# A change to a kernel

A Trainium2 kernel in Tile for eight cores. Each change is traced through the code before it is run; then its result is given, and at the end why.

## The inputs

From the reference program:

~~~python
kernel_name = 'mk_xattn_ffn_d1_seqx_r8_2f834d'
~~~

The reference program's inputs, by name, type and shape, before any split over the cores:

~~~text
x: bfloat16 [32, 128, 128]
ctx_1024: bfloat16 [32, 128, 128]
L0_xattn_wq_w: bfloat16 [16, 128, 8]
L0_xattn_wq_b: bfloat16 [16, 8]
L0_xattn_wk_w: bfloat16 [16, 128, 8]
L0_xattn_wk_b: bfloat16 [16, 8]
L0_xattn_wv_w: bfloat16 [16, 128, 8]
L0_xattn_wv_b: bfloat16 [16, 8]
L0_xattn_wo_w: bfloat16 [128, 128]
L0_xattn_wo_b: bfloat16 [128]
L0_ffn_norm_w: bfloat16 [128]
L0_ffn_w1: bfloat16 [512, 128]
L0_ffn_w3: bfloat16 [512, 128]
L0_ffn_w2: bfloat16 [128, 512]
L0_ffn_gate_w: bfloat16 [8, 128]
L0_ffn_a1: bfloat16 [8, 16, 128]
L0_ffn_b1: bfloat16 [8, 512, 16]
L0_ffn_a3: bfloat16 [8, 16, 128]
L0_ffn_b3: bfloat16 [8, 512, 16]
L0_ffn_a2: bfloat16 [8, 16, 512]
L0_ffn_b2: bfloat16 [8, 128, 16]
~~~

## The kernel

This version passes the check below.

~~~python
from contextlib import ExitStack
import concourse.bass as bass
from concourse import libnrt, mybir
BF = mybir.dt.bfloat16
F16 = mybir.dt.float16
F32 = mybir.dt.float32
I32 = mybir.dt.int32
U32 = mybir.dt.uint32
ALU = mybir.AluOpType
ACT = mybir.ActivationFunctionType
AX = mybir.AxisListType
GS = 256.0
CORES = ("core_a", "core_b", "hbm")
def input_shard_spec():
    return {
        "x": (CORES, None, None),
        "ctx_1024": (CORES, None, None),
    }
def kernel(tc, ins, outs):
    nc = tc.nc
    out = outs[0]
    I = {k: v[:] for k, v in ins.items()}
    PS = bass.MemoryType.PSUM
    V, S, T, P = nc.vector, nc.scalar, nc.tensor, nc.gpsimd
    with (
        tc.tile_pool(name="sb", bufs=1) as sb,
        tc.tile_pool(name="ps", bufs=7, space=PS) as ps,
        tc.tile_pool(name="acc", bufs=1, space=PS) as acc,
        ExitStack() as stack,
    ):
        def st(shape, dt, name):
            return sb.tile(shape, dt, name=name)
        def pt(shape, dt, name):
            return ps.tile(shape, dt, name=name, tag="r")
        def mm(o, lhsT, rhs, first=True):
            T.matmul(o, lhsT=lhsT, rhs=rhs, start=first, stop=True, skip_group_check=not first)
        def dma(eng, name, shape, src, dst=None):
            t = st(shape, BF, name)
            eng.dma_start(out=t[:] if dst is None else dst(t[:]), in_=src)
            return t
        every = st([128, 8, 2, 256], BF, "every")
        oview = out[:].rearrange("b s d -> (b s) d").rearrange("(r g p i) d -> g p r (i d)", r=8, g=2, i=2)
        with tc.manual_schedule():
            consts = constants(nc, I, st, dma)
            tcc = stack.enter_context(tc.collective(replica_groups=[list(range(8))], shared_outs=[every[:]], sems=2))
            mine = body(nc, I, st, pt, mm, dma, acc, sb, consts)
            for arm in tc.SwitchCoreId([mybir.EngineType.Pool, mybir.EngineType.SP], n=256):
                r = arm.logical % 8
                phys = [libnrt.logical_to_physical_core_id(arm.logical - r + k, arm.node_id_4) for k in range(8)]
                if r:
                    pa = libnrt.PhysicalAddress.from_phys(phys[0], node_id=arm.node_id_4)
                    for g in range(2):
                        tcc.remote_dma(
                            every[:, r, g],
                            mine[g][:],
                            remote_sem=tcc.sems[g],
                            pid=pa.pnc,
                            routing_id=pa.rid,
                            dma_engine_mask=libnrt.get_dma_mask_from_physical(arm.pa.phys, phys[0]),
                        )
                else:
                    tcc.wait_entry_barrier(synchronizes=[every[:]])
                    total = sum(bin(libnrt.get_dma_mask_from_physical(phys[k], phys[0])).count("1") for k in range(1, 8))
                    for g in range(2):
                        nc.sync.dma_start(out=oview[g][:, 0], in_=mine[g][:])
                        tcc.wait_inc(tcc.sems[g], total, acquire=[every[:]])
                        nc.sync.dma_start(out=oview[g][:, 1:8], in_=every[:, 1:8, g])
def constants(nc, I, st, dma):
    V, S, T, P = nc.vector, nc.scalar, nc.tensor, nc.gpsimd
    SP = nc.sync
    pair = "(g p i) d -> p g (i d)"
    flat = lambda t: t.rearrange("p g i d -> p g (i d)")
    S.preload_act_table_set("natural_log_exp_and_others")
    xs = dma(SP, "xs", [128, 2, 2, 128], I["x"].rearrange("b s d -> (b s) d").rearrange(pair, g=2, i=2), flat)
    ctx = dma(S, "ctx", [128, 2, 2, 128], I["ctx_1024"].rearrange("b s d -> (b s) d").rearrange(pair, g=2, i=2), flat)
    wn = st([48, 1024], BF, "wn")
    SP.dma_start(out=wn[0:16], in_=I["L0_xattn_wk_w"].rearrange("h d k -> h (d k)"))
    P.dma_start(out=wn[16:32], in_=I["L0_xattn_wv_w"].rearrange("h d k -> h (d k)"))
    P.dma_start(out=wn[32:48], in_=I["L0_xattn_wq_w"].rearrange("h d k -> h (d k)"))
    warm = st([128, 512], BF, "warm")
    V.memset(warm[:], 0.0)
    row0 = st([128, 128], BF, "row0")
    V.memset(row0[:], 0.0)
    V.memset(row0[0:1], 1.0)
    bkv = st([128, 256], BF, "bkv")
    V.memset(bkv[:], 0.0)
    SP.dma_start(out=bkv[0:1, 0:128], in_=I["L0_xattn_wk_b"].rearrange("h k -> (h k)").unsqueeze(0))
    S.dma_start(out=bkv[0:1, 128:256], in_=I["L0_xattn_wv_b"].rearrange("h k -> (h k)").unsqueeze(0))
    bq = dma(SP, "bq", [128, 1], I["L0_xattn_wq_b"].rearrange("h k -> (h k)").unsqueeze(1))
    sixteenth = st([1, 128], BF, "sixteenth")
    V.memset(sixteenth[:], 1.0 / 16)
    eps1 = st([128, 1], F32, "eps1")
    V.memset(eps1[:], 1e-5)
    eps2 = st([128, 1], F32, "eps2")
    V.memset(eps2[:], 1e-11)
    ident = st([128, 128], BF, "ident")
    P.memset(ident[:], 1.0)
    P.affine_select(out=ident[:], in_=ident[:], pattern=[[-1, 128]], compare_op=ALU.is_equal, fill=0.0, base=0, channel_multiplier=1)
    gmask = st([128, 16, 8], F32, "gmask")
    P.memset(gmask[:], 8.0 ** -0.5 / GS)
    pidx = st([128, 1], I32, "pidx")
    P.iota(pidx[:], pattern=[[0, 1]], base=0, channel_multiplier=1)
    P.affine_select(out=gmask[:], in_=gmask[:], pattern=[[-8, 16], [0, 8]], compare_op=ALU.is_ge, fill=0.0, base=0, channel_multiplier=1)
    P.affine_select(out=gmask[:], in_=gmask[:], pattern=[[8, 16], [0, 8]], compare_op=ALU.is_ge, fill=0.0, base=7, channel_multiplier=-1)
    return xs, ctx, wn, bq, bkv, warm, row0, sixteenth, eps1, eps2, ident, gmask, pidx
def body(nc, I, st, pt, mm, dma, acc, sb, consts):
    V, S, T, P = nc.vector, nc.scalar, nc.tensor, nc.gpsimd
    SP = nc.sync
    xs, ctx, wn, bq, bkv, warm, row0, sixteenth, eps1, eps2, ident, gmask, pidx = consts
    def fill(n, cols=512, p=None):
        if n == 0:
            return
        p = pt([128, 512], F32, "warm_p") if p is None else p
        for _ in range(n):
            mm(p[:, 0:cols], warm[:, 0:128], warm[:, 0:cols])
    fill(5)
    fill(1, 256)
    ecr = lambda t: t.rearrange("p e c r -> p e (c r)")
    dpc = lambda t: t.rearrange("d p c -> d (p c)")
    b1n = dma(SP, "b1n", [128, 8, 4, 16], I["L0_ffn_b1"].rearrange("e (p c) r -> p e (c r)", c=4), ecr)
    b3n = dma(SP, "b3n", [128, 8, 4, 16], I["L0_ffn_b3"].rearrange("e (p c) r -> p e (c r)", c=4), ecr)
    w2n = dma(P, "w2n", [128, 128, 4], I["L0_ffn_w2"], dpc)
    a2n = dma(P, "a2n", [128, 128, 4], I["L0_ffn_a2"].rearrange("e r f -> (e r) f"), dpc)
    w1n = dma(SP, "w1n", [128, 4, 128], I["L0_ffn_w1"].rearrange("(p c) d -> p c d", c=4))
    w3n = dma(SP, "w3n", [128, 4, 128], I["L0_ffn_w3"].rearrange("(p c) d -> p c d", c=4))
    gaten = dma(SP, "gaten", [8, 128], I["L0_ffn_gate_w"])
    normw = dma(SP, "normw", [128, 1], I["L0_ffn_norm_w"].unsqueeze(1))
    won = dma(SP, "won", [128, 128], I["L0_xattn_wo_w"])
    bo = dma(SP, "bo", [1, 128], I["L0_xattn_wo_b"].unsqueeze(0))
    a1n = dma(SP, "a1n", [128, 128], I["L0_ffn_a1"].rearrange("e r d -> (e r) d"))
    a3n = dma(SP, "a3n", [128, 128], I["L0_ffn_a3"].rearrange("e r d -> (e r) d"))
    b1c = st([128, 4, 8, 16], BF, "b1c")
    P.tensor_copy(b1c[:], b1n[:].rearrange("p e c r -> p c e r"))
    block1 = st([128, 128], F16, "block1")
    P.tensor_scalar(out=block1[:], in0=gmask[:].rearrange("p h k -> p (h k)"), scalar1=0.0, scalar2=None, op0=ALU.is_gt)
    b3c = st([128, 4, 8, 16], BF, "b3c")
    P.tensor_copy(b3c[:], b3n[:].rearrange("p e c r -> p c e r"))
    b2n = dma(P, "b2n", [128, 8, 16], I["L0_ffn_b2"].rearrange("e d r -> d e r"))
    normf = st([128, 1], F32, "normf")
    P.tensor_copy(normf[:], normw[:])
    def norm_stats(src, name, between=None):
        stats = st([128, 2, 6], F32, name + "_st")
        mv = st([128, 2, 2], F32, name + "_mv")
        for b in range(2):
            V.bn_stats(out=stats[:, b], in_=src[:, b])
            if b == 0 and between is not None:
                between()
        for b in range(2):
            V.bn_aggr(out=mv[:, b], in_=stats[:, b])
        return mv
    def inv_std(mv, scale, bias, name):
        rs = st([128, 2], F32, name + "_rs")
        inv_std_ln(rs, mv, scale, bias)
        return inv_std_exp(rs)
    def inv_std_exp(rs):
        S.activation(rs[:], rs[:], ACT.Exp, scale=-0.5)
        return rs
    def inv_std_ln(rs, mv, scale, bias):
        S.activation(rs[:], mv[:, :, 1], ACT.Ln, scale=scale, bias=bias[:])
    def norm_one(dst, src, mv, rs, b):
        V.tensor_scalar(out=dst[:, b], in0=src[:, b], scalar1=mv[:, b, 0:1], scalar2=rs[:, b : b + 1], op0=ALU.subtract, op1=ALU.mult)
    def norm_apply(src, mv, rs, name):
        dst = st([128, 2, 128], F16, name)
        for b in range(2):
            norm_one(dst, src, mv, rs, b)
        return dst
    gm = gmask[:].rearrange("p h k -> p (h k)")
    Y0 = acc.tile([128, 2, 2, 128], F32, name="Y0")
    epart = st([128, 1], F32, "epart")
    mva = norm_stats(xs[:, 0], "ln1_0")
    mvb = norm_stats(xs[:, 1], "ln1_1")
    ctxT = st([128, 4, 128], BF, "ctxT")
    def ctx_mm(g):
        p = pt([128, 2, 128], BF, "ctx_p")
        for i in range(2):
            T.transpose(p[:, i], ctx[:, g, i], ident[:])
        return p
    ctx_p0 = ctx_mm(0)
    ctx_p1 = ctx_mm(1)
    wqkv_p = pt([128, 8, 48], BF, "wqkv_p")
    for k in range(8):
        T.transpose(wqkv_p[:, k], wn[:].rearrange("h (d k) -> h d k", k=8)[:, :, k], ident[0:48, 0:48])
    rsa = inv_std(mva, 1.0, eps1, "ln1_0")
    rsb = st([128, 2], F32, "ln1_1_rs")
    inv_std_ln(rsb, mvb, 1.0, eps1)
    S.copy(ctxT[:, 2:4], ctx_p1[:])
    V.tensor_copy(ctxT[:, 0:2], ctx_p0[:])
    y0 = norm_apply(xs[:, 0], mva, rsa, "y0")
    ident16 = st([128, 128], F16, "ident16")
    V.tensor_copy(ident16[:], ident[:])
    negid = st([128, 128], F16, "negid")
    V.tensor_scalar(out=negid[:], in0=ident[:], scalar1=-1.0 / GS, scalar2=None, op0=ALU.mult)
    center = st([128, 128], F16, "center")
    V.tensor_scalar(out=center[:], in0=ident[:], scalar1=-1.0 / 128, scalar2=None, op0=ALU.add)
    wqkv = st([128, 48, 8], BF, "wqkv")
    S.copy(wqkv[:, 0:32], wqkv_p[:, :, 0:32].rearrange("p k h -> p h k"))
    inv_std_exp(rsb)
    V.tensor_copy(wqkv[:, 32:48], wqkv_p[:, :, 32:48].rearrange("p k h -> p h k"))
    y1 = norm_apply(xs[:, 1], mvb, rsb, "y1")
    wkv2 = wqkv[:, 0:32].rearrange("p h k -> p (h k)")
    wq2 = wqkv[:, 32:48].rearrange("p h k -> p (h k)")
    kv = [st([128, 2, 256], F16, "kv%d" % g) for g in range(2)]
    kv_p = [None, None]
    yT = [st([128, 256], F16, "yT%d" % g) for g in range(2)]
    qT = [st([128, 128, 2], F16, "qT%d" % g) for g in range(2)]
    q_p = [None, None]
    def kv_bias(g):
        kv_p[g] = [pt([128, 256], F32, "kv_p") for _ in range(2)]
        for i in range(2):
            mm(kv_p[g][i][:], row0[:], bkv[:])
    def kv_mm(g):
        for i in range(2):
            mm(kv_p[g][i][:], ctxT[:, 2 * g + i], wkv2, False)
    def kv_evac(g):
        S.copy(kv[g][:, 0], kv_p[g][0][:])
        (V.tensor_copy if g == 0 else S.copy)(kv[g][:, 1], kv_p[g][1][:])
    def yT_mm(g, y):
        p = pt([128, 2, 128], F16, "yT_p")
        for i in range(2):
            T.transpose(p[:, i], y[:, i], ident16[:])
        return p
    def yT_evac(g, p):
        (S.copy if g == 0 else V.tensor_copy)(yT[g][:], p[:].rearrange("p i s -> p (i s)"))
    def q_mm(g):
        q_p[g] = pt([128, 2, 128], F32, "q_p")
        mm(q_p[g][:].rearrange("p i s -> p (i s)"), wq2, yT[g][:])
    def q_evac(g):
        S.activation(qT[g][:].rearrange("p s i -> p i s"), q_p[g][:], ACT.Identity, bias=bq[:])
    G = [st([128, 2, 128], F16, "G%d" % g) for g in range(2)]
    def g_mm(g, b):
        p = pt([128, 128], F32, "g_p")
        h = slice(64 * b, 64 * b + 64)
        for i in range(2):
            mm(p[:], kv[g][h, i, 0:128], kv[g][h, i, 128:256], i == 0)
        V.tensor_tensor(out=G[g][:, b], in0=p[:], in1=gm, op=ALU.mult)
    kv_bias(0)
    kv_mm(0)
    yT_p0 = yT_mm(0, y0)
    kv_evac(0)
    yT_evac(0, yT_p0)
    kv_bias(1)
    g_mm(0, 0)
    g_mm(0, 1)
    q_mm(0)
    q_evac(0)
    yT_p1 = yT_mm(1, y1)
    yT_evac(1, yT_p1)
    kv_mm(1)
    kv_evac(1)
    Y = [[Y0[:, 0], Y0[:, 1]], [None, None]]
    woT = st([128, 128], F16, "woT")
    gateT = st([128, 8], F16, "gateT")
    gateN = st([128, 8], F16, "gateN")
    a13T = st([128, 2, 128], BF, "a13T")
    b2T = st([128, 128], BF, "b2T")
    w13T = st([128, 2, 4, 128], BF, "w13T")
    b13T = st([128, 2, 4, 128], BF, "b13T")
    w2T = st([128, 4, 128], BF, "w2T")
    a2T = st([128, 4, 128], BF, "a2T")
    def logits(g):
        p = pt([128, 2, 128], F32, "l_p")
        q = qT[g][:].rearrange("p s i -> p (s i)")
        for b in range(2):
            mm(p[:, b], q[:, 128 * b : 128 * b + 128], G[g][:, b], b == 0)
        return p[:].rearrange("p b (h k) -> p (b h) k", k=8)
    def sub_max(g, l3):
        mx = st([128, 32], F32, "mx%d" % g)
        V.tensor_reduce(out=mx[:], in_=l3, axis=AX.X, op=ALU.max)
        d = st([128, 2, 128], F16, "d%d" % g)
        V.tensor_tensor(out=d[:].rearrange("p b (h k) -> p (b h) k", k=8), in0=l3, in1=mx[:].unsqueeze(2).broadcast_to([128, 32, 8]), op=ALU.subtract)
        return d
    def softmax_exp(g, d, p=None):
        p = pt([128, 2, 128], F32, "dT_p") if p is None else p
        for b in range(2):
            mm(p[:, b], d[:, b], ident16[:], b == 0)
        exT = st([128, 256], F16, "exT%d" % g)
        S.activation(exT[:], p[:].rearrange("p b s -> p (b s)"), ACT.Exp, scale=GS)
        return p, exT
    def softmax_den(e):
        den = pt([128, 256], F32, "den")
        mm(den[:], block1[:], e[1][:])
        return den
    def softmax_ln(g, den):
        lnd = st([128, 256], F16, "lnd%d" % g)
        S.activation(lnd[:], den[:], ACT.Ln)
        return lnd
    def softmax_norm(g, e, lnd):
        pf = e[0][:].rearrange("p b s -> p (b s)")
        mm(pf, negid[:], lnd[:], False)
        prT = st([128, 128, 2], F16, "prT%d" % g)
        S.activation(prT[:].rearrange("p s i -> p (s i)"), pf, ACT.Exp, scale=GS)
        return prT
    def base_x(g, j):
        mm(Y[g][j].rearrange("p i d -> p (i d)"), ident[:], xs[:, g].rearrange("p i d -> p (i d)"), g == 1 or j == 0)
    def attn_out(g, prT, j):
        for i in range(2):
            mm(Y[g][j][:, i], prT[:, :, i], woT[:], False)
    def transpose_t(g, t):
        p = pt([128, 2, 128], F16, "tT_p")
        for i in range(2):
            T.transpose(p[:, i], t[:, i], ident16[:])
        return st([128, 2, 128], F16, "tT%d" % g), p
    def evac_t(tp, i):
        V.tensor_scalar(out=tp[0][:, i], in0=tp[1][:, i], scalar1=normf[:], scalar2=None, op0=ALU.mult)
    def evac_t_act(tp):
        S.activation(tp[0][:], tp[1][:], ACT.Copy, scale=normf[:])
    def neg_mean(mv, rs):
        nm = st([128, 2], F32, "nm")
        V.scalar_tensor_tensor(out=nm[:], in0=mv[:, :, 0], scalar=-1.0, in1=rs[:], op0=ALU.mult, op1=ALU.mult)
        return nm
    def norm_apply_act(src, rs, nm, name):
        dst = st([128, 2, 128], F16, name)
        for b in range(2):
            S.activation(dst[:, b], src[:, b], ACT.Identity, scale=rs[:, b : b + 1], bias=nm[:, b : b + 1])
        return dst
    def gate_mm(g, tT, gl=None):
        gl = pt([128, 2, 8], F32, "gl_p") if gl is None else gl
        for i in range(2):
            mm(gl[:, i], tT[:, i * 128 : i * 128 + 128], gateT[:], i == 0)
        return gl
    def gate(g, gl):
        m8 = st([128, 2, 8], F32, "m8_%d" % g)
        i8 = st([128, 2, 8], U32, "i8_%d" % g)
        for i in range(2):
            V.max(out=m8[:, i], in_=gl[:, i])
        for i in range(2):
            V.max_index(out=i8[:, i], in_max=m8[:, i], in_values=gl[:, i])
        ib = st([128, 2, 2], BF, "ib%d" % g)
        V.tensor_copy(ib[:], i8[:, :, 0:2].rearrange("p i j -> p j i"))
        return m8, ib
    def mask_mm(ib, j, p=None):
        p = pt([128, 2, 128], BF, "ibc")[:] if p is None else p
        for i in range(2):
            T.transpose(p[:, i], ib[:, j, i : i + 1].broadcast_to([128, 128]), ident[:])
        return p
    M = [st([128, 2, 256], BF, "M%d" % g) for g in range(2)]
    D = [st([128, 256], BF, "D%d" % g) for g in range(2)]
    um = [st([128, 2, 2, 256], BF, "um%d" % g) for g in range(2)]
    def mask(g, p):
        V.tensor_scalar(out=M[g][:, 0], in0=p, scalar1=epart[:], scalar2=None, op0=ALU.is_equal)
    def mask_diff(g, p):
        V.scalar_tensor_tensor(out=D[g][:], in0=p, scalar=epart[:], in1=M[g][:, 0], op0=ALU.is_equal, op1=ALU.subtract)
    def mask_second(g):
        P.tensor_tensor(out=M[g][:, 1], in0=D[g][:], in1=M[g][:, 0], op=ALU.add)
    def lora_mm(g, tT):
        u_p = pt([128, 2, 256], F32, "u_p")
        for a in range(2):
            mm(u_p[:, a], a13T[:, a], tT, a == 0)
        return u_p
    def lora_evac(g, u_p):
        u = st([128, 2, 256], BF, "u%d" % g)
        S.copy(u[:], u_p[:])
        return u
    def lora_mask(g, u, j):
        m = M[g][:, 0] if j == 0 else D[g][:]
        if g == 0 or j == 0:
            V.tensor_tensor(out=um[g][:, j], in0=u[:], in1=m.unsqueeze(1).broadcast_to([128, 2, 256]), op=ALU.mult)
        else:
            for a in range(2):
                P.tensor_tensor(out=um[g][:, j, a], in0=u[:, a], in1=m, op=ALU.mult)
    wts = [None, None]
    def slot_diff(m8, rs, g):
        dm = st([128, 2], F32, "dm%d" % g)
        P.tensor_tensor(out=dm[:], in0=m8[:, :, 0], in1=m8[:, :, 1], op=ALU.subtract)
        P.tensor_tensor(out=dm[:], in0=dm[:], in1=rs[:], op=ALU.mult)
        return dm
    def slot_weights(g, dm):
        th = st([128, 2], F32, "th%d" % g)
        S.activation(th[:], dm[:], ACT.Tanh, scale=0.5)
        w = st([128, 2, 2], F32, "wts%d" % g)
        P.tensor_scalar(out=w[:, 0], in0=th[:], scalar1=0.5, scalar2=0.5, op0=ALU.mult, op1=ALU.add)
        P.tensor_scalar(out=w[:, 1], in0=th[:], scalar1=-0.5, scalar2=0.5, op0=ALU.mult, op1=ALU.add)
        wts[g] = w
    def eight(p, f0, f1):
        for c in range(4):
            T.transpose(p[:, c], f0(c), ident[:])
        for c in range(4):
            T.transpose(p[:, 4 + c], f1(c), ident[:])
    def inv_std_steps(mv, name):
        h = st([128, 2], F32, name + "_h")
        w = st([128, 2], F32, name + "_rs")
        a = st([128, 2], F32, name + "_a")
        c = (1.0 + 1e-6) / 2
        steps = [
            lambda: V.tensor_scalar(out=h[:], in0=mv[:, :, 1], scalar1=c, scalar2=0.5e-11, op0=ALU.mult, op1=ALU.add),
            lambda: V.tensor_scalar(out=w[:].bitcast(I32), in0=h[:].bitcast(I32), scalar1=-0.5, scalar2=float(0x5F3759DF - 0x400000), op0=ALU.mult, op1=ALU.add),
        ] + [
            lambda: V.tensor_tensor(out=a[:], in0=w[:], in1=w[:], op=ALU.mult),
            lambda: V.tensor_tensor(out=a[:], in0=a[:], in1=h[:], op=ALU.mult),
            lambda: V.scalar_tensor_tensor(out=w[:], in0=a[:], scalar=-1.5, in1=w[:], op0=ALU.add, op1=ALU.mult),
        ] * 2
        it = iter(steps)
        return w, lambda: next(it)()
    def residual16(g):
        y = st([128, 2, 128], F16, "res%d" % g)
        S.copy(y[:], Y[g][0])
        return y
    w13_p = Y0[:].rearrange("p j i d -> p (j i d)").bitcast(BF).rearrange("p (c f) -> p c f", c=8)
    w13f = w13T[:].rearrange("p a c f -> p (a c) f")
    b13f = b13T[:].rearrange("p a c f -> p (a c) f")
    for c in range(4):
        T.transpose(w13_p[:, c], w1n[:, c], ident[:])
    L0 = logits(0)
    d0 = sub_max(0, L0)
    q_mm(1)
    q_evac(1)
    for c in range(4):
        T.transpose(w13_p[:, 4 + c], w3n[:, c], ident[:])
    g_mm(1, 0)
    g_mm(1, 1)
    w2_p = pt([128, 8, 128], BF, "wt4")
    eight(w2_p, lambda c: w2n[:, :, c], lambda c: a2n[:, :, c])
    S.copy(w13f[:, 0:4], w13_p[:, 0:4])
    V.tensor_scalar(out=pidx[:], in0=pidx[:], scalar1=4, scalar2=None, op0=ALU.logical_shift_right)
    V.tensor_copy(epart[:], pidx[:])
    e0 = softmax_exp(0, d0)
    L1 = logits(1)
    V.tensor_copy(w13f[:, 4:8], w13_p[:, 4:8])
    d1 = sub_max(1, L1)
    wtm = pt([128, 512], F32, "wtm")
    wt1 = wtm[:, 0:256].bitcast(BF).rearrange("p (a f) -> p a f", a=4)
    wo_p = wtm[:, 256:384]
    gc_p = wtm[:, 384:392]
    den0 = softmax_den(e0)
    S.copy(a2T[:], w2_p[:, 4:8])
    ln0 = softmax_ln(0, den0)
    V.tensor_copy(w2T[:], w2_p[:, 0:4])
    T.transpose(wt1[:, 0], a1n[:], ident[:])
    T.transpose(wt1[:, 1], a3n[:], ident[:])
    T.transpose(wt1[:, 2, 0:8], gaten[:], ident[0:8, 0:8])
    mm(wo_p, won[:], ident[:])
    mm(wo_p, sixteenth[:], bo[:], False)
    base_x(0, 0)
    S.copy(woT[:], wo_p)
    S.activation(gateN[:], wt1[:, 2, 0:8], ACT.Copy, scale=normf[:])
    b13_p = pt([128, 8, 128], BF, "wt3")
    dT1_p = pt([128, 2, 128], F32, "dT_p")
    pr0 = softmax_norm(0, e0, ln0)
    for b in range(2):
        mm(dT1_p[:, b], d1[:, b], ident16[:], b == 0)
    exT1 = st([128, 256], F16, "exT1")
    S.activation(exT1[:], dT1_p[:].rearrange("p b s -> p (b s)"), ACT.Exp, scale=GS)
    e1 = (dT1_p, exT1)
    for c in range(4):
        T.transpose(b13_p[:, c], b1c[:, c].rearrange("p e r -> p (e r)"), ident[:])
    rT0_p = pt([128, 2, 128], F16, "rT_p")
    V.tensor_copy(b13f[:, 0:4], b13_p[:, 0:4])
    attn_out(0, pr0, 0)
    xa_p = pt([128, 2, 128], F32, "xa_p")
    mm(xa_p[:].rearrange("p i d -> p (i d)"), ident[:], xs[:, 0].rearrange("p i d -> p (i d)"))
    for i in range(2):
        mm(xa_p[:, i], pr0[:, :, i], woT[:], False)
    den1 = softmax_den(e1)
    res0 = residual16(0)
    mm(gc_p, center[:], gateN[:])
    for c in range(4):
        T.transpose(b13_p[:, 4 + c], b3c[:, c].rearrange("p e r -> p (e r)"), ident[:])
    S.copy(gateT[:], gc_p)
    ln1 = softmax_ln(1, den1)
    Y[1][0] = pt([128, 2, 128], F32, "xb_p")[:]
    base_x(1, 0)
    mv0 = st([128, 2, 2], F32, "mv0")
    st0 = st([128, 2, 6], F32, "st0")
    V.bn_stats(out=st0[:, 0], in_=xa_p[:, 0])
    V.bn_stats(out=st0[:, 1], in_=xa_p[:, 1])
    for b in range(2):
        V.bn_aggr(out=mv0[:, b], in_=st0[:, b])
    rT0 = st([128, 256], F16, "rT0")
    for i in range(2):
        T.transpose(rT0_p[:, i], res0[:, i], ident16[:])
    V.tensor_copy(rT0[:], rT0_p[:].rearrange("p i s -> p (i s)"))
    V.tensor_copy(b13f[:, 4:8], b13_p[:, 4:8])
    b2_p = pt([128, 128], BF, "b2_p")
    T.transpose(b2_p[:], b2n[:].rearrange("p e r -> p (e r)"), ident[:])
    rs0 = inv_std(mv0, 1.0 + 1e-6, eps2, "ln2_0")
    pr1 = softmax_norm(1, e1, ln1)
    gl0 = gate_mm(0, rT0)
    fill(3, 256, xa_p[:].rearrange("p i d -> p (i d)"))
    S.activation(a13T[:], wt1[:, 0:2], ACT.Copy, scale=2.0)
    attn_out(1, pr1, 0)
    S.activation(b2T[:], b2_p[:], ACT.Copy, scale=2.0)
    res1 = residual16(1)
    S.preload_act_table_set("silu_and_others")
    t0 = norm_apply(res0, mv0, rs0, "t0")
    m80, ib0 = gate(0, gl0)
    tp0 = transpose_t(0, t0)
    tT0 = tp0[0][:].rearrange("p i s -> p (i s)")
    V.tensor_scalar(out=tp0[0][:], in0=tp0[1][:], scalar1=normf[:], scalar2=None, op0=ALU.mult)
    st1 = st([128, 2, 6], F32, "st1")
    V.bn_stats(out=st1[:, 0], in_=res1[:, 0])
    fill(2, 256, xa_p[:].rearrange("p i d -> p (i d)"))
    ibc00 = mask_mm(ib0, 0)
    ibc01 = mask_mm(ib0, 1)
    mask(0, ibc00[:].rearrange("p i s -> p (i s)"))
    V.bn_stats(out=st1[:, 1], in_=res1[:, 1])
    u0_p = lora_mm(0, tT0)
    dm0 = slot_diff(m80, rs0, 0)
    mv1 = st([128, 2, 2], F32, "mv1")
    tTs = [tT0, None]
    vm = [st([128, 2, 256], BF, "vm%d" % g) for g in range(2)]
    mine = [st([128, 256], BF, "mine%d" % g) for g in range(2)]
    hs, avs, vps, z = {}, {}, {}, {}
    def A(k, j):
        h = hs[k]
        s = sb.tile([128, 256], BF, name="silu", bufs=4)
        S.activation(s[:], h[:, 0], ACT.Silu)
        av = sb.tile([128, 256], BF, name="av", bufs=6)
        V.tensor_tensor(out=av[:], in0=s[:], in1=h[:, 1], op=ALU.mult)
        avs[k, j] = av
    def HB(k):
        g, c = divmod(k, 4)
        if k not in hs:
            hs[k] = pt([128, 2, 256], F32, "h_p")
        for a in range(2):
            mm(hs[k][:, a], w13T[:, a, c], tTs[g], a == 0)
    def H(k, j):
        g, c = divmod(k, 4)
        for a in range(2):
            mm(hs[k][:, a], b13T[:, a, c], um[g][:, j, a], False)
    def O(k, j):
        g, c = divmod(k, 4)
        if k == 0 and j == 0:
            vps[g] = pt([128, 2, 256], F32, "vps")
            vps[g, 0], vps[g, 1] = vps[g][:, 0], vps[g][:, 1]
        av = avs.pop((k, j))
        mm(vps[g, j], a2T[:, c], av[:], c == 0 and (j == 0 or g == 1))
        for i in range(2):
            mm(Y[g][j][:, i], av[:, i * 128 : i * 128 + 128], w2T[:, c], False)
    def lora_out(g, j=None):
        if j is None:
            V.tensor_tensor(out=vm[g][:], in0=vps[g][:], in1=M[g][:], op=ALU.mult)
        else:
            V.tensor_tensor(out=vm[g][:, j], in0=vps[g, j], in1=M[g][:, j], op=ALU.mult)
    def B2(g, j):
        for i in range(2):
            mm(Y[g][j][:, i], vm[g][:, j, i * 128 : i * 128 + 128], b2T[:], False)
    def scale0(g):
        for i in range(2):
            z[g, i] = st([128, 128], F32, "z%d%d" % (g, i))
            S.activation(z[g, i][:], Y[g][0][:, i], ACT.Copy, scale=wts[g][:, 0, i : i + 1])
    def final(g, i):
        V.scalar_tensor_tensor(out=mine[g][:, i * 128 : i * 128 + 128], in0=Y[g][1][:, i], scalar=wts[g][:, 1, i : i + 1], in1=z[g, i][:], op0=ALU.mult, op1=ALU.add)
    HB(0)
    HB(1)
    hs[2] = pt([128, 2, 256], F32, "h_p")
    misc = pt([128, 512], F32, "misc")
    rT1_p = misc[:, 0:128].bitcast(F16).rearrange("p (i s) -> p i s", i=2)
    ibc1_p = misc[:, 128:384].bitcast(BF).rearrange("p (j s) -> p j s", j=2)
    gl1_p = misc[:, 384:400].rearrange("p (i e) -> p i e", i=2)
    hs[3] = pt([128, 2, 256], F32, "h_p")
    for i in range(2):
        T.transpose(rT1_p[:, i], res1[:, i], ident16[:])
    for a in range(2):
        V.tensor_tensor(out=um[0][:, 0, a], in0=u0_p[:, a], in1=M[0][:, 0], op=ALU.mult)
    V.bn_aggr(out=mv1[:, 0], in_=st1[:, 0])
    V.bn_aggr(out=mv1[:, 1], in_=st1[:, 1])
    mask_diff(0, ibc01[:].rearrange("p i s -> p (i s)"))
    rs1, newton = inv_std_steps(mv1, "ln2_1")
    newton()
    rT1 = st([128, 256], F16, "rT1")
    S.copy(rT1[:], rT1_p.rearrange("p i s -> p (i s)"))
    u0 = lora_evac(0, u0_p)
    for a in range(2):
        P.tensor_tensor(out=um[0][:, 1, a], in0=u0[:, a], in1=D[0][:], op=ALU.mult)
    base_x(0, 1)
    attn_out(0, pr0, 1)
    gl1 = gate_mm(1, rT1, gl1_p)
    H(0, 0)
    H(1, 0)
    for _ in range(5):
        newton()
    A(0, 0)
    for _ in range(2):
        newton()
    t1 = norm_apply(res1, mv1, rs1, "t1")
    HB(2)
    H(2, 0)
    A(1, 0)
    HB(3)
    H(3, 0)
    A(2, 0)
    for i in range(2):
        T.transpose(rT1_p[:, i], t1[:, i], ident16[:])
    m81, ib1 = gate(1, gl1)
    O(0, 0)
    A(3, 0)
    tT1 = st([128, 256], F16, "tT1")
    tTs[1] = tT1[:]
    S.activation(tT1[:], rT1_p.rearrange("p i s -> p (i s)"), ACT.Copy, scale=normf[:])
    dm1 = slot_diff(m81, rs1, 1)
    O(1, 0)
    for j in range(2):
        mask_mm(ib1, j, ibc1_p[:, j].rearrange("p (i s) -> p i s", i=2))
    mask(1, ibc1_p[:, 0])
    O(2, 0)
    u1_p = lora_mm(1, tTs[1])
    u1 = lora_evac(1, u1_p)
    mask_diff(1, ibc1_p[:, 1])
    H(0, 1)
    O(3, 0)
    A(0, 1)
    lora_mask(1, u1, 0)
    H(1, 1)
    A(1, 1)
    lora_mask(1, u1, 1)
    O(0, 1)
    H(2, 1)
    A(2, 1)
    O(1, 1)
    H(3, 1)
    A(3, 1)
    mask_second(0)
    HB(4)
    H(4, 0)
    A(4, 0)
    O(2, 1)
    HB(5)
    H(5, 0)
    A(5, 0)
    O(3, 1)
    lora_out(0)
    HB(6)
    mask_second(1)
    vps1a = pt([128, 256], F32, "vps")
    vps[1, 0] = vps1a[:]
    Y[1][0] = pt([128, 2, 128], F32, "Y1a")[:]
    base_x(1, 0)
    attn_out(1, pr1, 0)
    H(6, 0)
    slot_weights(0, dm0)
    A(6, 0)
    HB(7)
    H(7, 0)
    A(7, 0)
    Y1b = pt([128, 2, 128], F32, "Y1b")
    Y[1][1] = Y1b[:]
    O(4, 0)
    H(4, 1)
    B2(0, 0)
    B2(0, 1)
    A(4, 1)
    O(5, 0)
    H(5, 1)
    scale0(0)
    slot_weights(1, dm1)
    base_x(1, 1)
    attn_out(1, pr1, 1)
    O(6, 0)
    H(6, 1)
    A(5, 1)
    final(0, 0)
    A(6, 1)
    final(0, 1)
    vps1b = pt([128, 256], F32, "vps")
    vps[1, 1] = vps1b[:]
    O(7, 0)
    H(7, 1)
    A(7, 1)
    O(4, 1)
    O(5, 1)
    lora_out(1, 0)
    O(6, 1)
    O(7, 1)
    lora_out(1, 1)
    B2(1, 0)
    scale0(1)
    B2(1, 1)
    final(1, 0)
    final(1, 1)
    return mine
~~~

## The check

Each version is built for the chip and then run in the instruction-level simulator with its race detector on. The run must end, and the outputs must be finite and agree with the reference within bounds. A version can fail by a data race, a semaphore race, a deadlock, NaN or inf, wrong values, a read of memory that it has not written, or a refusal by the build. The simulator fills memory that was never written with NaN and refuses most reads of bytes that still belong to an earlier tile. Tile gives a tile its slot at its first write; tiles of one tag take their slots in the order in which the code first writes them, while other ready work may be reordered; a deadlock over slots is found when the kernel is built.

## Change 1, to the kernel above

~~~diff
--- before.py
+++ after.py
@@ -358,19 +358,6 @@
         else:
             for a in range(2):
                 P.tensor_tensor(out=um[g][:, j, a], in0=u[:, a], in1=m, op=ALU.mult)
-    wts = [None, None]
-    def slot_diff(m8, rs, g):
-        dm = st([128, 2], F32, "dm%d" % g)
-        P.tensor_tensor(out=dm[:], in0=m8[:, :, 0], in1=m8[:, :, 1], op=ALU.subtract)
-        P.tensor_tensor(out=dm[:], in0=dm[:], in1=rs[:], op=ALU.mult)
-        return dm
-    def slot_weights(g, dm):
-        th = st([128, 2], F32, "th%d" % g)
-        S.activation(th[:], dm[:], ACT.Tanh, scale=0.5)
-        w = st([128, 2, 2], F32, "wts%d" % g)
-        P.tensor_scalar(out=w[:, 0], in0=th[:], scalar1=0.5, scalar2=0.5, op0=ALU.mult, op1=ALU.add)
-        P.tensor_scalar(out=w[:, 1], in0=th[:], scalar1=-0.5, scalar2=0.5, op0=ALU.mult, op1=ALU.add)
-        wts[g] = w
     def eight(p, f0, f1):
         for c in range(4):
             T.transpose(p[:, c], f0(c), ident[:])
@@ -488,42 +475,101 @@
     V.tensor_scalar(out=tp0[0][:], in0=tp0[1][:], scalar1=normf[:], scalar2=None, op0=ALU.mult)
     st1 = st([128, 2, 6], F32, "st1")
     V.bn_stats(out=st1[:, 0], in_=res1[:, 0])
-    fill(2, 256, xa_p[:].rearrange("p i d -> p (i d)"))
     ibc00 = mask_mm(ib0, 0)
     ibc01 = mask_mm(ib0, 1)
-    mask(0, ibc00[:].rearrange("p i s -> p (i s)"))
-    V.bn_stats(out=st1[:, 1], in_=res1[:, 1])
-    u0_p = lora_mm(0, tT0)
-    dm0 = slot_diff(m80, rs0, 0)
+    st1 = st([128, 2, 6], F32, "st1")
     mv1 = st([128, 2, 2], F32, "mv1")
-    tTs = [tT0, None]
+    rs1, newton = inv_std_steps(mv1, "ln2_1")
+    t1 = st([128, 2, 128], F16, "t1")
+    rT1 = st([128, 256], F16, "rT1")
+    tT1 = st([128, 256], F16, "tT1")
+    tTs = [tT0, tT1[:]]
+    us = [st([128, 2, 256], BF, "u%d" % g) for g in range(2)]
+    m81 = st([128, 2, 8], F32, "m8_1")
+    i81 = st([128, 2, 8], U32, "i8_1")
+    ib1 = st([128, 2, 2], BF, "ib1")
+    m8s, rss = [m80, m81], [rs0, rs1]
+    dms = [st([128, 2], F32, "dm%d" % g) for g in range(2)]
+    ths = [st([128, 2], F32, "th%d" % g) for g in range(2)]
+    wts = [st([128, 2, 2], F32, "wts%d" % g) for g in range(2)]
     vm = [st([128, 2, 256], BF, "vm%d" % g) for g in range(2)]
     mine = [st([128, 256], BF, "mine%d" % g) for g in range(2)]
-    hs, avs, vps, z = {}, {}, {}, {}
-    def A(k, j):
-        h = hs[k]
-        s = sb.tile([128, 256], BF, name="silu", bufs=4)
-        S.activation(s[:], h[:, 0], ACT.Silu)
-        av = sb.tile([128, 256], BF, name="av", bufs=6)
-        V.tensor_tensor(out=av[:], in0=s[:], in1=h[:, 1], op=ALU.mult)
-        avs[k, j] = av
+    hs, ss, avs, vps, z, up, small = {}, {}, {}, {}, {}, {}, {}
+    def stats1(b):
+        V.bn_stats(out=st1[:, b], in_=res1[:, b])
+    def aggr1(b):
+        V.bn_aggr(out=mv1[:, b], in_=st1[:, b])
+    def rT1_mm():
+        misc = pt([128, 512], F32, "misc")
+        small["rT"] = misc[:, 0:128].bitcast(F16).rearrange("p (i s) -> p i s", i=2)
+        small["ibc"] = misc[:, 128:384].bitcast(BF).rearrange("p (j s) -> p j s", j=2)
+        small["gl"] = misc[:, 384:400].rearrange("p (i e) -> p i e", i=2)
+        for i in range(2):
+            T.transpose(small["rT"][:, i], res1[:, i], ident16[:])
+    def rT1_evac():
+        S.copy(rT1[:], small["rT"].rearrange("p i s -> p (i s)"))
+    def gl1_mm():
+        gate_mm(1, rT1, small["gl"])
+    def gate1_max(i):
+        V.max(out=m81[:, i], in_=small["gl"][:, i])
+    def gate1_index(i):
+        V.max_index(out=i81[:, i], in_max=m81[:, i], in_values=small["gl"][:, i])
+    def gate1_cast():
+        V.tensor_copy(ib1[:], i81[:, :, 0:2].rearrange("p i j -> p j i"))
+    def ibc1_mm():
+        for j in range(2):
+            mask_mm(ib1, j, small["ibc"][:, j].rearrange("p (i s) -> p i s", i=2))
+    def t1_norm(b):
+        norm_one(t1, res1, mv1, rs1, b)
+    def tT1_mm():
+        small["tT"] = pt([128, 2, 128], F16, "tT_p")
+        for i in range(2):
+            T.transpose(small["tT"][:, i], t1[:, i], ident16[:])
+    def tT1_evac():
+        S.activation(tT1[:], small["tT"][:].rearrange("p i s -> p (i s)"), ACT.Copy, scale=normf[:])
+    def u_mm(g):
+        up[g] = lora_mm(g, tTs[g])
+    def u_evac(g):
+        S.copy(us[g][:], up[g][:])
+    def um_first(a):
+        V.tensor_tensor(out=um[0][:, 0, a], in0=up[0][:, a], in1=M[0][:, 0], op=ALU.mult)
+    def um_one():
+        V.tensor_tensor(out=um[1][:, 0], in0=us[1][:], in1=M[1][:, 0].unsqueeze(1).broadcast_to([128, 2, 256]), op=ALU.mult)
+    def um_diff(g, a):
+        P.tensor_tensor(out=um[g][:, 1, a], in0=us[g][:, a], in1=D[g][:], op=ALU.mult)
+    def second_sum(j):
+        Y[1][j] = pt([128, 2, 128], F32, "Y1")[:]
+        base_x(1, j)
+        attn_out(1, pr1, j)
+    def second_sum0():
+        base_x(0, 1)
+        attn_out(0, pr0, 1)
     def HB(k):
         g, c = divmod(k, 4)
-        if k not in hs:
-            hs[k] = pt([128, 2, 256], F32, "h_p")
+        hs[k] = pt([128, 2, 256], F32, "h_p")
         for a in range(2):
             mm(hs[k][:, a], w13T[:, a, c], tTs[g], a == 0)
     def H(k, j):
         g, c = divmod(k, 4)
         for a in range(2):
             mm(hs[k][:, a], b13T[:, a, c], um[g][:, j, a], False)
+    def SI(k, j):
+        ss[k, j] = sb.tile([128, 256], BF, name="silu", bufs=8)
+        S.activation(ss[k, j][:], hs[k][:, 0], ACT.Silu)
+    def AV(k, j):
+        avs[k, j] = sb.tile([128, 256], BF, name="av", bufs=8)
+        V.tensor_tensor(out=avs[k, j][:], in0=ss.pop((k, j))[:], in1=hs[k][:, 1], op=ALU.mult)
     def O(k, j):
         g, c = divmod(k, 4)
-        if k == 0 and j == 0:
-            vps[g] = pt([128, 2, 256], F32, "vps")
-            vps[g, 0], vps[g, 1] = vps[g][:, 0], vps[g][:, 1]
+        first = (g, j) not in vps
+        if first:
+            v = pt([128, 2, 256] if g == 0 else [128, 256], F32, "vps")
+            if g == 0:
+                vps[g], vps[g, 0], vps[g, 1] = v, v[:, 0], v[:, 1]
+            else:
+                vps[g, j] = v[:]
         av = avs.pop((k, j))
-        mm(vps[g, j], a2T[:, c], av[:], c == 0 and (j == 0 or g == 1))
+        mm(vps[g, j], a2T[:, c], av[:], first)
         for i in range(2):
             mm(Y[g][j][:, i], av[:, i * 128 : i * 128 + 128], w2T[:, c], False)
     def lora_out(g, j=None):
@@ -534,137 +580,155 @@
     def B2(g, j):
         for i in range(2):
             mm(Y[g][j][:, i], vm[g][:, j, i * 128 : i * 128 + 128], b2T[:], False)
-    def scale0(g):
-        for i in range(2):
-            z[g, i] = st([128, 128], F32, "z%d%d" % (g, i))
-            S.activation(z[g, i][:], Y[g][0][:, i], ACT.Copy, scale=wts[g][:, 0, i : i + 1])
+    def slot_diff(g):
+        P.tensor_tensor(out=dms[g][:], in0=m8s[g][:, :, 0], in1=m8s[g][:, :, 1], op=ALU.subtract)
+        P.tensor_tensor(out=dms[g][:], in0=dms[g][:], in1=rss[g][:], op=ALU.mult)
+    def slot_tanh(g):
+        S.activation(ths[g][:], dms[g][:], ACT.Tanh, scale=0.5)
+    def slot_weights(g):
+        P.tensor_scalar(out=wts[g][:, 0], in0=ths[g][:], scalar1=0.5, scalar2=0.5, op0=ALU.mult, op1=ALU.add)
+        P.tensor_scalar(out=wts[g][:, 1], in0=ths[g][:], scalar1=-0.5, scalar2=0.5, op0=ALU.mult, op1=ALU.add)
+    def scale0(g, i):
+        z[g, i] = st([128, 128], F32, "z%d%d" % (g, i))
+        S.activation(z[g, i][:], Y[g][0][:, i], ACT.Copy, scale=wts[g][:, 0, i : i + 1])
     def final(g, i):
         V.scalar_tensor_tensor(out=mine[g][:, i * 128 : i * 128 + 128], in0=Y[g][1][:, i], scalar=wts[g][:, 1, i : i + 1], in1=z[g, i][:], op0=ALU.mult, op1=ALU.add)
+    stats1(1)
+    slot_diff(0)
+    u_mm(0)
+    stats1(0)
+    aggr1(1)
     HB(0)
+    mask(0, ibc00[:].rearrange("p i s -> p (i s)"))
+    rT1_mm()
+    aggr1(0)
+    HB(3)
+    um_first(1)
+    slot_tanh(0)
+    rT1_evac()
     HB(1)
-    hs[2] = pt([128, 2, 256], F32, "h_p")
-    misc = pt([128, 512], F32, "misc")
-    rT1_p = misc[:, 0:128].bitcast(F16).rearrange("p (i s) -> p i s", i=2)
-    ibc1_p = misc[:, 128:384].bitcast(BF).rearrange("p (j s) -> p j s", j=2)
-    gl1_p = misc[:, 384:400].rearrange("p (i e) -> p i e", i=2)
-    hs[3] = pt([128, 2, 256], F32, "h_p")
-    for i in range(2):
-        T.transpose(rT1_p[:, i], res1[:, i], ident16[:])
-    for a in range(2):
-        V.tensor_tensor(out=um[0][:, 0, a], in0=u0_p[:, a], in1=M[0][:, 0], op=ALU.mult)
-    V.bn_aggr(out=mv1[:, 0], in_=st1[:, 0])
-    V.bn_aggr(out=mv1[:, 1], in_=st1[:, 1])
+    slot_weights(0)
+    newton()
     mask_diff(0, ibc01[:].rearrange("p i s -> p (i s)"))
-    rs1, newton = inv_std_steps(mv1, "ln2_1")
+    u_evac(0)
+    H(0, 0)
+    gl1_mm()
     newton()
-    rT1 = st([128, 256], F16, "rT1")
-    S.copy(rT1[:], rT1_p.rearrange("p i s -> p (i s)"))
-    u0 = lora_evac(0, u0_p)
-    for a in range(2):
-        P.tensor_tensor(out=um[0][:, 1, a], in0=u0[:, a], in1=D[0][:], op=ALU.mult)
-    base_x(0, 1)
-    attn_out(0, pr0, 1)
-    gl1 = gate_mm(1, rT1, gl1_p)
-    H(0, 0)
     H(1, 0)
-    for _ in range(5):
-        newton()
-    A(0, 0)
-    for _ in range(2):
-        newton()
-    t1 = norm_apply(res1, mv1, rs1, "t1")
+    mask_second(0)
+    SI(0, 0)
+    newton()
+    gate1_max(1)
+    H(3, 0)
+    um_first(0)
+    SI(1, 0)
+    second_sum0()
+    AV(0, 0)
+    SI(3, 0)
+    um_diff(0, 0)
+    second_sum(1)
+    AV(1, 0)
     HB(2)
     H(2, 0)
-    A(1, 0)
-    HB(3)
-    H(3, 0)
-    A(2, 0)
-    for i in range(2):
-        T.transpose(rT1_p[:, i], t1[:, i], ident16[:])
-    m81, ib1 = gate(1, gl1)
+    AV(3, 0)
+    um_diff(0, 1)
     O(0, 0)
-    A(3, 0)
-    tT1 = st([128, 256], F16, "tT1")
-    tTs[1] = tT1[:]
-    S.activation(tT1[:], rT1_p.rearrange("p i s -> p (i s)"), ACT.Copy, scale=normf[:])
-    dm1 = slot_diff(m81, rs1, 1)
+    newton()
+    gate1_index(1)
+    SI(2, 0)
+    O(3, 0)
+    newton()
+    gate1_max(0)
+    newton()
     O(1, 0)
-    for j in range(2):
-        mask_mm(ib1, j, ibc1_p[:, j].rearrange("p (i s) -> p i s", i=2))
-    mask(1, ibc1_p[:, 0])
+    gate1_index(0)
+    AV(2, 0)
+    H(0, 1)
+    newton()
+    gate1_cast()
+    H(3, 1)
+    newton()
+    SI(0, 1)
+    ibc1_mm()
+    t1_norm(0)
+    slot_diff(1)
+    SI(3, 1)
+    t1_norm(1)
+    H(2, 1)
+    AV(0, 1)
+    H(1, 1)
+    slot_tanh(1)
+    SI(2, 1)
     O(2, 0)
-    u1_p = lora_mm(1, tTs[1])
-    u1 = lora_evac(1, u1_p)
-    mask_diff(1, ibc1_p[:, 1])
-    H(0, 1)
-    O(3, 0)
-    A(0, 1)
-    lora_mask(1, u1, 0)
-    H(1, 1)
-    A(1, 1)
-    lora_mask(1, u1, 1)
+    AV(3, 1)
+    slot_weights(1)
+    SI(1, 1)
+    tT1_mm()
+    AV(2, 1)
     O(0, 1)
-    H(2, 1)
-    A(2, 1)
-    O(1, 1)
-    H(3, 1)
-    A(3, 1)
-    mask_second(0)
-    HB(4)
-    H(4, 0)
-    A(4, 0)
+    tT1_evac()
+    O(3, 1)
+    AV(1, 1)
     O(2, 1)
+    mask(1, small["ibc"][:, 0])
+    u_mm(1)
+    mask_diff(1, small["ibc"][:, 1])
     HB(5)
-    H(5, 0)
-    A(5, 0)
-    O(3, 1)
-    lora_out(0)
+    u_evac(1)
     HB(6)
     mask_second(1)
-    vps1a = pt([128, 256], F32, "vps")
-    vps[1, 0] = vps1a[:]
-    Y[1][0] = pt([128, 2, 128], F32, "Y1a")[:]
-    base_x(1, 0)
-    attn_out(1, pr1, 0)
+    O(1, 1)
+    HB(4)
+    um_one()
+    HB(7)
+    um_diff(1, 0)
+    lora_out(0)
+    H(7, 0)
     H(6, 0)
-    slot_weights(0, dm0)
-    A(6, 0)
-    HB(7)
-    H(7, 0)
-    A(7, 0)
-    Y1b = pt([128, 2, 128], F32, "Y1b")
-    Y[1][1] = Y1b[:]
+    um_diff(1, 1)
+    SI(7, 0)
+    H(4, 0)
+    SI(6, 0)
+    B2(0, 1)
+    AV(7, 0)
+    B2(0, 0)
+    SI(4, 0)
+    H(5, 0)
+    AV(6, 0)
+    scale0(0, 0)
+    second_sum(0)
+    SI(5, 0)
+    AV(4, 0)
+    H(7, 1)
+    scale0(0, 1)
+    H(6, 1)
+    AV(5, 0)
+    SI(7, 1)
+    H(4, 1)
+    final(0, 1)
+    SI(6, 1)
+    O(7, 0)
+    AV(7, 1)
+    SI(4, 1)
+    H(5, 1)
+    AV(6, 1)
     O(4, 0)
-    H(4, 1)
-    B2(0, 0)
-    B2(0, 1)
-    A(4, 1)
+    SI(5, 1)
+    O(6, 0)
+    AV(4, 1)
+    O(7, 1)
+    AV(5, 1)
+    O(6, 1)
+    final(0, 0)
     O(5, 0)
-    H(5, 1)
-    scale0(0)
-    slot_weights(1, dm1)
-    base_x(1, 1)
-    attn_out(1, pr1, 1)
-    O(6, 0)
-    H(6, 1)
-    A(5, 1)
-    final(0, 0)
-    A(6, 1)
-    final(0, 1)
-    vps1b = pt([128, 256], F32, "vps")
-    vps[1, 1] = vps1b[:]
-    O(7, 0)
-    H(7, 1)
-    A(7, 1)
-    O(4, 1)
     O(5, 1)
     lora_out(1, 0)
-    O(6, 1)
-    O(7, 1)
+    O(4, 1)
+    B2(1, 0)
     lora_out(1, 1)
-    B2(1, 0)
-    scale0(1)
+    scale0(1, 1)
     B2(1, 1)
+    scale0(1, 0)
+    final(1, 1)
     final(1, 0)
-    final(1, 1)
     return mine
~~~

### Trace

1. Hunks, in the diff's order.
 - Hunk 1 removes `wts`, `slot_diff` and `slot_weights` (SBUF tags dm, th, wts).
 - Hunk 2a removes a `fill(2, 256, xa_p...)` and the direct calls of `mask`, `bn_stats`, `lora_mm` and `slot_diff`. It declares `st1` a second time and allocates `rs1/newton`, `t1`, `rT1`, `tT1`, `us`, `m81`, `i81`, `ib1`, `dms`, `ths` and `wts`.
 - Hunk 2b splits work into small functions: `stats1`, `aggr1`, `rT1_mm`, `gl1_mm`, `gate1_*`, `um_first`, `um_one`, `um_diff`, `second_sum`.
 - Hunk 2c turns `A` into `SI` and `AV` (tags silu and av, now 8 buffers each), and `O` takes `first` from `vps`.
 - Hunk 3 re-adds the slot functions, makes `scale0` per `i`, and replaces the whole call list with a new order over PSUM tag "r" (7 slots).

2. `st1` twice. Tag "st1" has one slot. The first tile is written by `V.bn_stats(out=st1[:, 0], in_=res1[:, 0])` and never read, so its last access is that write. The second tile's first write is `stats1(1)`, on the same engine and later in the code. `stats1(0)` then writes the other half, and both halves of the second tile exist before `aggr1(1)` and `aggr1(0)` respectively. Closed.

3. Newton steps. `inv_std_steps` offers 2 + 3*2 = 8 steps. Calls in the new list: after `slot_weights(0)`, after `gl1_mm()`, after `SI(0, 0)`, after `O(0, 0)`, after `O(3, 0)`, after `gate1_max(0)`, after `H(0, 1)`, after `H(3, 1)`. That makes 8, the first after both `aggr1` calls and the last before `t1_norm(0)` and `slot_diff(1)`. The count agrees.

4. PSUM slots: does any first write find all 7 held by tiles whose last access is later? Acc holds `Y0`, 2 KiB, one bank. The tag "r" tiles go:
 - `ibc00`, `ibc01`, u0, h0 make 4; `mask(0)` frees `ibc00`; misc, h3, h1 bring 6; `mask_diff(0)` frees `ibc01`.
 - `um_first(0)` is u0's last read, leaving h0, misc, h3, h1. `second_sum(1)` gives 5, `HB(2)` 6, the first `O(0, 0)` takes vps for 7, a full pool but not over it.
 - `tT1_mm` comes after `AV(0, 1)`, `AV(3, 1)`, which freed h0 and h3, so it makes 6. `u_mm(1)` comes after `tT1_evac`, `AV(2, 1)` and `AV(1, 1)`.
 - Later: Y11, vps and h5, h6, h4, h7 make 6; `lora_out(0)` frees vps; Y10 gives 6; `O(7, 0)` 7; before `O(7, 1)` the reads `AV(7, 1)`, `AV(6, 1)`, `AV(4, 1)` have freed three.
 No slot cycle shows.

5. `first` in `O` for g = 0. Both halves share one bank, and `O(0, 1)` now carries start, which by the Trainium skill's PSUM page clears the written-bits of the whole bank, not its data. Could it spoil group j = 0? The j = 0 order is `O(0, 0)`, `O(3, 0)`, `O(1, 0)`, `O(2, 0)`, and `O(0, 1)` follows all four. TensorE matmuls complete in program order. Group 0 is finished, its data stays. For g = 1 each half is its own tile.

6. misc bank. `rT1_evac()` precedes `gl1_mm()`, whose start clears the bank's bits; nothing in it accumulates from earlier. `ibc1_mm` follows `gate1_cast`, and each gate max precedes its own index: `gate1_max(1)`, `gate1_index(1)`, `gate1_max(0)`, `gate1_index(0)`. All of `m81`, `i81` is written before the cast and `slot_diff(1)`. Closed.

7. `um[0][:, 0, a]`. Who writes both halves before the first H? The passing code had `for a in range(2): V.tensor_tensor(out=um[0][:, 0, a], ...)` before `H(0, 0)`. Now the writer is `um_first(a)`, called twice:
 - `um_first(1)` after `HB(3)`: writes `um[0][:, 0, 1]`.
 - `um_first(0)` after `H(3, 0)`: writes `um[0][:, 0, 0]`.
 The reader is `mm(hs[k][:, a], b13T[:, a, c], um[g][:, j, a], False)`. First trip, `H(0, 0)` with a = 0: moving operand `um[0][:, 0, 0]`, 256 bf16 columns. The calls up to it since the declaration of `um` include only `um_first(1)` as a writer of this tile. `um_diff(0, a)` writes `um[0][:, 1, a]`, another half, and is later still. `um_one` writes `um[1]`.

8. Can the framework reorder the write ahead of the read? Dependencies come from accesses in code order, so `H(0, 0)`, `H(1, 0)` and `H(3, 0)` stand as readers before the `um_first(0)` write, which must wait for them as write after read. A semaphore therefore keeps the write behind the three matmuls; it cannot come first. The tile `um0` has its own SBUF tag with one buffer and is allocated once, so no earlier write under that name filled those bytes. The three H calls read 512 bytes per partition that no instruction of this kernel wrote.

9. Consequence. The simulator's fill there is NaN. `hs[0][:, 0]`, `hs[1][:, 0]`, `hs[3][:, 0]` would accumulate it, `SI(0, 0)` passes it to silu, and it would reach `O(0, 0)` and `Y[0][0]`. The unwritten read comes before any of that.

10. Other halves: `um[0][:, 1, 0]` and `um[0][:, 1, 1]` are written by `um_diff(0, 0)` and `um_diff(0, 1)` before `H(0, 1)`. `um_one()` precedes `H(7, 0)`, and both `um_diff(1, a)` precede `H(7, 1)`. `final(0, 1)` follows `scale0(0, 1)`, `B2(0, 1)`, and `final(0, 0)` follows `scale0(0, 0)`. These stand.

11. Weighing. The slots, Newton count and bank clears hold. The misplacement of `um_first(0)` after `H(0, 0)`, `H(1, 0)` and `H(3, 0)` is certain on every schedule, and is met at the a = 0 matmul of `H(0, 0)`. The forecast is a read of memory that was never written, with NaN spreading as the second-best description.

Verdict before the run: it reads memory that it has not written, or goes out of bounds (chance of passing: 3 in 100).

### Result

The version read memory that it had not written, or went out of bounds.

~~~text
concourse.bass_interp.WorkerFailure: Worker process crashed during simulation: 1 (exit code 1), 2 (exit code 1), 3 (exit code 1), 4 (exit code 1), 5 (exit code 1), 6 (exit code 1), 7 (exit code 1), 8 (exit code 1)
Worker 1 raised RuntimeError: Attempt to read data for sbuf tensor um0_295 (id: 72) accessed memory that's uninitialized
(The other workers' errors are in this exception's `raised`, and on stderr.)
~~~

## Trying a fix

Steps 7 and 8 found this fault. The message's `um0_295` is `um[0]`, named `um0`. The bytes it calls uninitialized are likely `um[0][:, 0, 0]`, read at `H(0, 0)` before `um_first(0)`. Workers 1 to 8 all crashed, as they run the same call list.

~~~diff
--- before.py
+++ after.py
@@ -605,4 +605,5 @@
     HB(3)
     um_first(1)
+    um_first(0)
     slot_tanh(0)
     rT1_evac()
@@ -621,5 +622,4 @@
     gate1_max(1)
     H(3, 0)
-    um_first(0)
     SI(1, 0)
     second_sum0()
~~~

Both halves of `um[0][:, 0]` are now written before `H(0, 0)`, and their inputs from `u_mm(0)` and `mask(0)` already exist there. The early write adds no tile and lets `u_p` go no later, so the seven PSUM slots still suffice. All eight `newton()` calls keep their places. Each `H(k, 1)` still follows `AV(k, 0)`, and each `O` follows its `AV`. What remains is a hidden fault, such as the second start into the `vps` bank, which comes after group 0 is complete. Chance of passing: 88 in 100.

The patched version passed the check.

The run confirms that both writes before `H(0, 0)` close the unwritten read and that no second fault shows in the simulator; the patched version was not run on a chip. The patch cures the fault. It gives up only the late place of `um_first(0)`, which now precedes the first `newton()` and `mask_diff(0, ...)` on VectorE; any place after `mask(0, ...)` and before `H(0, 0)` would do. The forecast's "second start into the `vps` bank" does not exist: `O(0, 0)` enters both halves in `vps`, so `first` is False at `O(0, 1)`.

## Why change 1 failed

The deciding rule is that a read needs an earlier write in code order: Tile takes dependencies from that order, so a later write waits behind the reads. It comes from the code and the message. Before the change, `for a in range(2)` wrote both parts ahead of the first H call.

A chip would be harmed too (not run): three of the four chunks would add the product of leftover bytes, and nothing later replaces them.

The trace in hindsight. The forecast before the run was right. Step 7 decided it, listing the writers of `um[0][:, 0, 0]` before `H(0, 0)`; step 8 rightly adds that the late write cannot overtake the reads.

Step 5 is false where it says "`O(0, 1)` now carries start". The first O call, `O(0, 0)`, executes `vps[g], vps[g, 0], vps[g, 1] = v, v[:, 0], v[:, 1]`, so (0, 1) is already in `vps` and `first` is False. There is no second clear of that bank; `O(0, 0)` cleared its bits and `O(0, 1)` overwrites where they are still clear.

The recounts of steps 3 and 4 hold: 8 Newton calls for 8 steps, and 7 slots at most. The failing run stopped at the read and said nothing of the later values. The patched version, with the rest of the new call list unchanged, passed the check, its values included.

To carry over. When a loop that fills parts of one tile is split into per-part calls and rescheduled, list for each part the writer and the first reader in the new code order; Tile keeps that order and cannot supply a write placed after the read.
